# A change to a kernel

A Trainium2 kernel in Tile for eight cores. Each change is traced through the code before it is run; then its result is given, and at the end why.

## The inputs

From the reference program:

~~~python
kernel_name = 'mk_prb_d1_jaxref_r4_431418'
~~~

The reference program's inputs, by name, type and shape, before any split over the cores:

~~~text
L0_attn_hidden_states: bfloat16 [8, 512, 512]
L0_attn_w_q: bfloat16 [512, 512]
L0_attn_w_kv: bfloat16 [64, 512]
L0_attn_w_proj: bfloat16 [512, 512]
L0_attn_b_proj: bfloat16 [512]
L0_ffn_gate_w: bfloat16 [32, 512]
L0_ffn_gate_bias: bfloat16 [32]
L0_ffn_fc1_w: bfloat16 [256, 512]
L0_ffn_fc2_w: bfloat16 [512, 256]
L0_ffn_w1: bfloat16 [32, 256, 256]
L0_ffn_w2: bfloat16 [32, 256, 256]
L0_ffn_shared_up_w: bfloat16 [1024, 512]
L0_ffn_shared_down_w: bfloat16 [512, 1024]
~~~

## The kernel

This version passes the check below.

~~~python
import numpy as np
import ml_dtypes
import concourse.tile as tile
import concourse.bass as bass
from concourse import mybir
from concourse.dve_ops import TENSOR_MUL_SAT, TENSOR_TENSOR_REDUCE_ADD_MIN
from concourse.libnrt import (PhysicalAddress, get_dma_mask_from_physical,
                              logical_to_physical_core_id)
F32 = mybir.dt.float32
BF = mybir.dt.bfloat16
FP16 = mybir.dt.float16
U16 = mybir.dt.uint16
U32 = mybir.dt.uint32
I32 = mybir.dt.int32
AF = mybir.ActivationFunctionType
ALU = mybir.AluOpType
AX = mybir.AxisListType
NBF = ml_dtypes.bfloat16
def input_shard_spec():
    return {"L0_attn_hidden_states": (("core_a", "core_b", "hbm"), None, None)}
def _tables():
    d = 32
    inv = 1.0 / 10000.0 ** (np.arange(0, d, 2, dtype=np.float32) / d)
    t = np.arange(512, dtype=np.float32)
    fr = np.einsum("i,j->ij", t, inv)
    fr = np.concatenate([fr, fr], -1)
    sb = (np.arange(0, d, 2, dtype=np.float32) + 0.4 * d) / (1.4 * d)
    pw = (t - 256) / 128
    sc = sb[None, :] ** pw[:, None]
    sc = np.concatenate([sc, sc], -1)
    sgn = np.concatenate([-np.ones(16), np.ones(16)])[None, :]
    cq, sq = np.cos(fr) * sc, np.sin(fr) * sc * sgn
    ck, sk = np.cos(fr) / sc / 32, np.sin(fr) / sc / 32 * sgn
    tb = np.stack([cq, sq, ck, sk], 1)
    return np.ascontiguousarray(
        tb.reshape(4, 128, 4, 32).transpose(1, 0, 2, 3)).astype(np.float32)
def kernel(tc, ins, outs):
    nc = tc.nc
    x = ins["L0_attn_hidden_states"][0]
    W = {k[3:]: v for k, v in ins.items()}
    of = outs[0].rearrange("b s f -> (b s) f")
    E = mybir.EngineType
    p_ = np.arange(128)
    cb = np.zeros((128, 768), np.float32)
    cb[:, 0:128] = np.eye(128)
    cb[:, 128:256] = p_[:, None] < p_[None, :]
    cb[:, 640:768] = np.triu(np.full((128, 128), -1e30), 1)
    ch = np.zeros((128, 184), np.float16)
    ch[:, 0:16] = np.arange(16)
    ch[:, 16:48] = np.arange(32) - 32
    ch[:, 48:176] = (p_[:, None] % 16 == p_[None, :] % 16)
    ch[:, 176:184] = (p_[:, None] // 16 == np.arange(8)[None, :])
    tb_ = _tables().reshape(128, 512).astype(NBF)
    c16_d = nc.inline_tensor(np.concatenate([cb.astype(NBF).view(np.uint16), tb_.view(np.uint16),
                                             ch.view(np.uint16)], 1), "c16_c")
    cf = np.zeros((128, 4 + 512), np.float32)
    cf[:, 0:4] = p_[:, None] + 128 * np.arange(4)[None, :]
    cf[:, 4:] = _tables().reshape(128, 512)
    cf_d = nc.inline_tensor(cf, "cf_c")
    with tc.sbuf_pool(name="s", bufs=1) as sp, tc.psum_pool(name="pa", bufs=1) as pa:
        def T(shape, dt, name, bufs=1, tag=None):
            return sp.tile(shape, dt, name=name, bufs=bufs, tag=tag or name)
        def PS(name, shape=(128, 512), dt=F32, tag="mm", bufs=None, pool=pa):
            bufs = bufs or {"mm": 2}.get(tag, 1)
            return pool.tile(list(shape), dt, name=name, tag=tag, bufs=bufs)
        man = tc.manual_schedule(engines={E.PE, E.Activation, E.DVE, E.SP, E.Pool})
        man.__enter__()
        def tload(dst, src):
            return nc.sync.dma_start_transpose(out=dst, in_=src)
        def loadT(name, src, cols, **kw):
            t = T([128, cols // 128, src.shape[0]], BF, name, **kw)
            tload(t[:], src)
            return t
        xs = T([128, 4, 512], BF, "xs")
        for b in range(4):
            (nc.sync if b < 2 else nc.scalar).dma_start(out=xs[:, b, :], in_=x[b * 128:(b + 1) * 128, :])
        xT = loadT("xT", x, 512, tag="b4")
        gT = loadT("gT", W["ffn_gate_w"][:, :], 512)
        cct = T([128, 1464], U16, "cct")
        nc.sync.dma_start(out=cct[:], in_=c16_d[:, :])
        cbt = cct[:, 0:768].bitcast(BF)
        tabh = cct[:, 768:1280].bitcast(BF).rearrange("p (b k d) -> p b k d", b=4, k=4)
        cht = cct[:, 1280:1464].bitcast(FP16)
        idn, tri = cbt[:, 0:128], cbt[:, 128:256]
        gbias = T([128, 32], BF, "gbias")
        nc.scalar.dma_start(out=gbias[:],
                            in_=W["ffn_gate_bias"].rearrange("(o e) -> o e", o=1).broadcast_to([128, 32]))
        ones = T([128, 128], BF, "ones")
        nc.vector.memset(ones[:], 1.0)
        warm = T([128, 1], F32, "warm")
        nc.vector.memset(warm[:], 1.0)
        epst = T([128, 2], F32, "epst")
        nc.vector.memset(epst[:, 0:1], 1e-5)
        nc.vector.memset(epst[:, 1:2], 1e-30)
        nc.scalar.preload_act_table_set("natural_log_exp_and_others")
        wkvT = loadT("wkvT", W["attn_w_kv"][:, :], 512)
        cft = T([128, 516], F32, "cft")
        nc.sync.dma_start(out=cft[:], in_=cf_d[:, :])
        tab = cft[:, 4:516].rearrange("p (b k d) -> p b k d", b=4, k=4)
        wqT = loadT("wqT", W["attn_w_q"][:, :], 512)
        fc1T = loadT("fc1T", W["ffn_fc1_w"][:, :], 512)
        upT = loadT("upT", W["ffn_shared_up_w"][:, :], 512)
        w1f = W["ffn_w1"].rearrange("e i l -> (e i) l")
        w2f = W["ffn_w2"].rearrange("e l i -> (e l) i")
        w1T = [[T([128, 2, 1024], BF, f"w1T{g}{i}") for i in range(2)] for g in range(4)]
        w2T = [[T([128, 2, 1024], BF, f"w2T{g}{i}") for i in range(2)] for g in range(4)]
        downT = T([128, 8, 512], BF, "downT", 1, "upT")
        fc2T = T([128, 2, 512], BF, "fc2T", 1, "fc1T")
        bpr = T([128, 512], BF, "bpr")
        def wload():
            for g in range(4):
                for i in range(2):
                    r0 = g * 2048 + i * 1024
                    yield tload(w1T[g][i][:], w1f[r0:r0 + 1024, :])
                    yield tload(w2T[g][i][:], w2f[r0:r0 + 1024, :])
                if g == 1:
                    yield nc.sync.dma_start(out=bpr[:], in_=W["attn_b_proj"].rearrange("(o e) -> o e", o=1)
                                            .broadcast_to([128, 512]))
                    yield tload(downT[:, 0:4, :], W["ffn_shared_down_w"][:, 0:512])
                    yield tload(downT[:, 4:8, :], W["ffn_shared_down_w"][:, 512:1024])
            yield tload(projT[:], W["attn_w_proj"][:, :])
            yield tload(fc2T[:], W["ffn_fc2_w"][:, :])
        wl = wload()
        def wnext(n):
            for _ in range(n):
                next(wl, None)
        wnext(3)
        gsc = T([128, 4, 8], F32, "gsc")
        nc.gpsimd.memset(gsc[:], -1e30)
        g2 = T([128, 4, 8], F32, "g2")
        nc.gpsimd.memset(g2[:], 3e38)
        idx = T([128, 136], U16, "idx")
        nc.gpsimd.memset(idx[:, 128:136], 0)
        idw = T([128, 40], U16, "idw")
        nc.gpsimd.memset(idw[:, 32:40], 0)
        sw = T([128, 2, 4, 128], BF, "sw")
        nc.gpsimd.memset(sw[:], 0.0)
        swT = T([128, 512, 2], BF, "swT")
        cidx = T([128, 4, 40], U16, "cidx")
        nc.gpsimd.memset(cidx[:], 0)
        vaug = T([128, 4, 33], BF, "vaug")
        nc.gpsimd.memset(vaug[:, :, 32:33], 1.0)
        yg = [T([128, 516, 2], BF, f"yg{g}") for g in range(4)]
        for g in range(4):
            nc.gpsimd.memset(yg[g][:], 0.0)
        st = T([128, 4, 6], F32, "st")
        mv = T([128, 4, 2], F32, "mv")
        rs = T([128, 4], F32, "rs")
        xn = T([128, 4, 512], BF, "xn", 1, "xnon")
        xnT = T([128, 4, 512], BF, "xnT")
        for b in range(4):
            nc.vector.bn_stats(out=st[:, b, :], in_=xs[:, b, :])
            nc.vector.bn_aggr(out=mv[:, b, :], in_=st[:, b, :])
        nc.scalar.activation(rs[:], mv[:, :, 1], AF.Ln, bias=epst[:, 0:1])
        nc.scalar.activation(rs[:], rs[:], AF.Exp, scale=-0.5)
        nb = T([128, 4], F32, "nb")
        nc.vector.scalar_tensor_tensor(nb[:], mv[:, :, 0], -1.0, rs[:], op0=ALU.mult, op1=ALU.mult)
        pb1_cm = tc.psum_pool(name="pb1", bufs=1)
        pb1 = pb1_cm.__enter__()
        GA = lambda name, shape, dt=F32: PS(name, shape, dt, tag="ga", bufs=2, pool=pb1)
        pg = GA("pg", (128, 5, 32))
        for c in range(4):
            nc.tensor.matmul(pg[:, 4, :], lhsT=ones[:], rhs=gT[:, c, :], start=(c == 0), stop=False,
                             skip_group_check=True)
        for b in range(4):
            for c in range(4):
                nc.tensor.matmul(pg[:, b, :], lhsT=xT[:, c, b * 128:(b + 1) * 128], rhs=gT[:, c, :],
                                 start=False, stop=(b == 3 and c == 3), skip_group_check=True)
        bce = lambda ap: ap.unsqueeze(2).broadcast_to([128, 4, 32])
        lg = T([128, 4, 32], F32, "lg")
        gs = T([128, 32], F32, "gs")
        tmp = T([128, 4, 32], F32, "tmpg")
        sg = T([128, 4, 32], F32, "sg")
        def normv(b):
            if b < 2:
                nc.scalar.activation(xn[:, b, :], xs[:, b, :], AF.Identity, bias=nb[:, b:b + 1], scale=rs[:, b:b + 1])
            else:
                nc.vector.tensor_scalar(xn[:, b, :], xs[:, b, :], mv[:, b, 0:1], rs[:, b:b + 1],
                                        op0=ALU.subtract, op1=ALU.mult)
        def norm(b):
            if b < 2:
                normv(b)
            pt = PS(f"xt{b}", (128, 4, 128), BF, tag="q", bufs=2, pool=pb1)
            for c in range(4):
                nc.tensor.transpose(pt[:, c, :], xn[:, b, c * 128:(c + 1) * 128], idn)
            return pt
        xt = {}
        for b in (2, 3):
            normv(b)
        for b in range(2):
            xt[b] = norm(b)
        nc.vector.tensor_copy(gs[:], pg[:, 4, :])
        nc.vector.tensor_tensor(tmp[:], gs[:].unsqueeze(1).broadcast_to([128, 4, 32]), bce(mv[:, :, 0]), ALU.mult)
        nc.vector.tensor_tensor(lg[:], pg[:, 0:4, :], tmp[:], ALU.subtract)
        nc.vector.tensor_tensor(lg[:], lg[:], bce(rs[:]), ALU.mult)
        nc.scalar.activation(sg[:], lg[:], AF.Exp, scale=-1.0)
        for b in range(4):
            if b > 1:
                xt[b] = norm(b)
            nc.scalar.copy(xnT[:, :, b * 128:(b + 1) * 128], xt[b][:])
        nc.vector.tensor_scalar(sg[:], sg[:], 1.0, None, op0=ALU.add)
        nc.vector.reciprocal(sg[:], sg[:])
        sb = T([128, 4, 32], F32, "sb")
        nc.vector.tensor_tensor(sb[:], sg[:], gbias[:].unsqueeze(1).broadcast_to([128, 4, 32]), ALU.add)
        hs = T([128, 8, 512], BF, "hs")
        upp = {}
        def up(i, tag, ev=True):
            p = upp[i] = PS(f"up{i}", tag=tag, pool=pa if tag != "pp" else psp)
            for c in range(4):
                nc.tensor.matmul(p[:], lhsT=upT[:, c, i * 128:(i + 1) * 128], rhs=xnT[:, c, :],
                                 start=(c == 0), stop=(c == 3))
            if ev:
                up_out(i)
        def up_out(i):
            p = upp[i]
            if i > 5:
                nc.vector.tensor_scalar(hs[:, i, :], p[:], 0.0, None, op0=ALU.max)
            else:
                nc.scalar.activation(hs[:, i, :], p[:], AF.Relu)
        def sq(i, dve):
            if dve:
                nc.vector.tensor_tensor(hs[:, i, :], hs[:, i, :], hs[:, i, :], ALU.mult)
            else:
                nc.scalar.activation(hs[:, i, :], hs[:, i, :], AF.Square)
        pk = PS("pk", (128, 4, 64), tag="mm")
        for b in range(4):
            for c in range(4):
                nc.tensor.matmul(pk[:, b, :], lhsT=xnT[:, c, b * 128:(b + 1) * 128], rhs=wkvT[:, c, :],
                                 start=(b == 0 and c == 0), stop=(b == 3 and c == 3), skip_group_check=True)
        kf = T([128, 4, 32], F32, "kf")
        nc.scalar.copy(kf[:], pk[:, :, 0:32])
        nc.scalar.copy(vaug[:, :, 0:32], pk[:, :, 32:64])
        pq, qf = {}, {}
        def qproj(b):
            pq[b] = PS(f"pq{b}", tag="q", pool=pb1, bufs=2)
            for c in range(4):
                nc.tensor.matmul(pq[b][:], lhsT=xnT[:, c, b * 128:(b + 1) * 128], rhs=wqT[:, c, :],
                                 start=(c == 0), stop=(c == 3))
            tag = "pb" if b in (0, 3) else "pT"
            qf[b] = T([128, 16, 32], BF if b < 3 else F32, f"qf{b}", 3, tag)
            nc.scalar.copy(qf[b][:].rearrange("p h d -> p (h d)"), pq[b][:])
        qproj(0)
        t8 = T([128, 16, 8], F32, "t8")
        for i in range(16):
            nc.vector.max(t8[:, i, :], sb[:, i // 4, (i % 4) * 8:(i % 4) * 8 + 8])
        t8v = t8[:].rearrange("p (b g) k -> p b g k", b=4)
        nc.vector.tensor_tensor(gsc[:, :, 0:4], t8v[:, :, :, 0], t8v[:, :, :, 1], ALU.add)
        g8 = T([128, 4, 8], F32, "g8")
        for b in range(4):
            nc.vector.max(g8[:, b, :], gsc[:, b, :])
        nc.vector.tensor_copy(g2[:, :, 0:2], g8[:, :, 0:2])
        gm = T([128, 4, 8], F32, "gm")
        for b in range(4):
            nc.vector.match_replace(gm[:, b, :], g2[:, b, :], gsc[:, b, :], -2e30)
        sel = T([128, 4, 4], BF, "sel")
        nc.vector.tensor_scalar(sel[:], gm[:, :, 0:4], -2e30, None, op0=ALU.is_equal)
        pr = GA("pr", (128, 5, 4))
        nc.tensor.matmul(pr[:, 0:4, :], lhsT=tri, rhs=sel[:], start=True, stop=False, skip_group_check=True)
        for b in range(3):
            nc.tensor.matmul(pr[:, b + 1:4, :], lhsT=ones[:],
                             rhs=sel[:, b:b + 1, :].broadcast_to([128, 3 - b, 4]),
                             start=False, stop=False, skip_group_check=True)
        for b in range(4):
            nc.tensor.matmul(pr[:, 4, :], lhsT=ones[:], rhs=sel[:, b, :], start=False, stop=(b == 3),
                             skip_group_check=True)
        qproj(3)
        xlp = T([128, 512, 2], BF, "xlp")
        def xlat(l):
            p = PS(f"xl{l}", tag=f"y{l}")
            for c in range(4):
                nc.tensor.matmul(p[:], lhsT=fc1T[:, c, l * 128:(l + 1) * 128], rhs=xnT[:, c, :],
                                 start=(c == 0), stop=(c == 3))
            nc.scalar.copy(xlp[:, :, l], p[:])
        xlat(0)
        qkT = T([128, 4, 5, 128], BF, "qkT")
        qk = [T([128, 640], BF, f"qk{b}") for b in range(4)]
        k1 = T([128, 2, 4, 32], F32, "k1", 3, "h")
        pl = nc.gpsimd
        pl.tensor_tensor(k1[:, 0], kf[:], tab[:, :, 2, :], ALU.mult)
        pl.tensor_tensor(k1[:, 1, :, 0:16], kf[:, :, 16:32], tab[:, :, 3, 0:16], ALU.mult)
        pl.tensor_tensor(k1[:, 1, :, 16:32], kf[:, :, 0:16], tab[:, :, 3, 16:32], ALU.mult)
        for b in range(4):
            pl.tensor_tensor(qk[b][:, 512:640].rearrange("p (j d) -> p j d", j=4),
                             k1[:, 0, b:b + 1, :].broadcast_to([128, 4, 32]),
                             k1[:, 1, b:b + 1, :].broadcast_to([128, 4, 32]), ALU.add)
        def rotary_ops(b, eng):
            dt, tb = (BF, tabh) if b < 3 else (F32, tab)
            q1 = T([128, 16, 32], dt, f"q1{b}", 3, "t")
            q2 = T([128, 16, 32], dt, f"q2{b}", 3, "h")
            pv = qf[b]
            bc = lambda k, lo, hi: tb[:, b, k, lo:hi].unsqueeze(1).broadcast_to([128, 16, hi - lo])
            yield eng.tensor_tensor(q1[:], pv[:], bc(0, 0, 32), ALU.mult)
            yield eng.tensor_tensor(q2[:, :, 0:16], pv[:, :, 16:32], bc(1, 0, 16), ALU.mult)
            yield eng.tensor_tensor(q2[:, :, 16:32], pv[:, :, 0:16], bc(1, 16, 32), ALU.mult)
            yield eng.tensor_tensor(qk[b][:, 0:512].rearrange("p (h d) -> p h d", d=32), q1[:], q2[:], ALU.add)
        def rotary(b, eng):
            for _ in rotary_ops(b, eng):
                pass
        def flip(b):
            tload(qkT[:, b], qk[b][:])
        rotary(3, nc.gpsimd)
        regs, shp, py, hh = {}, {}, {}, {}
        def load_counts(*engines):
            for en in engines:
                _, regs[en] = nc.values_load_multi_w_load_instructions(
                    cnti[0:1, 0:4], engines=[en], min_val=1, max_val=512,
                    skip_runtime_bounds_check_because="counts of 512 tokens, at least 1")
        def shapes():
            for g in range(4):
                n_pe, n_act, n_dve = regs[E.PE][g], regs[E.Activation][g], regs[E.DVE][g]
                sp1, sp2 = nc.tensor.shape_register(2 * g), nc.tensor.shape_register(2 * g + 1)
                nc.tensor.move_shape([sp1, sp2], [[(1, n_pe)], [(2, n_pe)]])
                sa1, sa2, sa3 = (nc.scalar.shape_register(3 * g + i) for i in range(3))
                nc.scalar.move_shape([sa1, sa2, sa3], [[(1, n_act), (512, 2)], [(1, n_act)], [(2, n_act)]])
                sv = (nc.vector.shape_register(2 * g), nc.vector.shape_register(2 * g + 1))
                nc.vector.move_shape(list(sv), [[(1, n_dve)], [(2, n_dve)]])
                shp[g] = (sp1, sp2, sa1, sa2, sa3, sv)
        msb = T([128, 4, 32], F32, "msb")
        gneg = T([128, 4, 4], F32, "gneg")
        v = T([128, 4, 4], F32, "v")
        m8 = T([128, 4, 8], F32, "m8")
        p16 = T([128, 4, 4], F32, "p16")
        c16 = T([128, 4, 4], F32, "c16")
        mk = T([128, 4, 32], F32, "mk")
        cw = T([128, 4, 32], F32, "cw")
        ws = T([128, 4], F32, "ws")
        b16 = T([128, 16, 32], FP16, "b16", 6, "swb")
        a16 = T([128, 16, 16], FP16, "a16")
        a16r = T([128, 16, 8, 16], FP16, "a16r", 3, "pT")
        nc.vector.tensor_scalar(gneg[:], gm[:, :, 0:4], -2e30, -1e30, op0=ALU.not_equal, op1=ALU.mult)
        nc.vector.tensor_tensor(msb[:].rearrange("p b (g k) -> p b g k", g=4),
                                sb[:].rearrange("p b (g k) -> p b g k", g=4),
                                gneg[:].unsqueeze(3).broadcast_to([128, 4, 4, 8]), ALU.add)
        for b in range(4):
            nc.vector.max(m8[:, b, :], msb[:, b, :])
        nc.vector.scalar_tensor_tensor(v[:], pr[:, 0:4, :], -512.0, sel[:], op0=ALU.add, op1=ALU.mult)
        for b in range(4):
            nc.vector.match_replace(mk[:, b, :], m8[:, b, :], msb[:, b, :], -2e30)
        nc.vector.tensor_scalar(p16[:], v[:], 0.0625, -0.46875, op0=ALU.mult, op1=ALU.add)
        nc.vector.scalar_tensor_tensor(cw[:], mk[:], -2e30, sg[:], op0=ALU.is_equal, op1=ALU.mult)
        nc.vector.tensor_scalar(c16[:], p16[:], 12582912.0, -12582912.0, op0=ALU.add, op1=ALU.add)
        nc.vector.tensor_reduce(ws[:], cw[:], axis=AX.X, op=ALU.add)
        nc.vector.scalar_tensor_tensor(p16[:], c16[:], -16.0, v[:], op0=ALU.mult, op1=ALU.add)
        nc.vector.reciprocal(ws[:], ws[:])
        nc.vector.tensor_tensor(a16[:], cht[:, 0:16].unsqueeze(1).broadcast_to([128, 16, 16]),
                                p16[:].rearrange("p b g -> p (b g)").unsqueeze(2).broadcast_to([128, 16, 16]),
                                ALU.is_equal)
        nc.vector.scalar_tensor_tensor(cw[:], cw[:], 2.5, bce(ws[:]), op0=ALU.mult, op1=ALU.mult)
        nc.scalar.activation(cw[:], cw[:], AF.Ln, bias=epst[:, 1:2])
        for l in range(2):
            nc.scalar.activation(sw[:, l].rearrange("p b (g z) -> p b g z", g=4)[:, :, :, 0:4],
                                 cw[:].rearrange("p b (g a l) -> p b g a l", g=4, l=2)[:, :, :, :, l], AF.Exp, scale=0.5)
        xlat(1)
        nc.vector.tensor_tensor(a16[:].rearrange("p (b g) m -> p b (g m)", b=4),
                                a16[:].rearrange("p (b g) m -> p b (g m)", b=4),
                                cft[:, 0:4].unsqueeze(2).broadcast_to([128, 4, 64]), ALU.mult)
        nc.vector.tensor_tensor(b16[:], cht[:, 16:48].unsqueeze(1).broadcast_to([128, 16, 32]),
                                c16[:].rearrange("p b g -> p (b g)").unsqueeze(2).broadcast_to([128, 16, 32]),
                                ALU.is_equal)
        for i in (0, 8):
            nc.vector.tensor_copy(a16r[:, i:i + 8],
                                  a16[:, i:i + 8, :].unsqueeze(2).broadcast_to([128, 8, 8, 16]))
        cnti = T([128, 4], I32, "cnti")
        nc.vector.tensor_scalar(cnti[:], pr[:, 4, :], 1.0, None, op0=ALU.max)
        xpos = T([128, 4, 4, 8], FP16, "xpos")
        nc.vector.tensor_tensor(xpos[:].rearrange("p g b j -> p b g j"),
                                cht[:, 176:184].unsqueeze(1).unsqueeze(1).broadcast_to([128, 4, 4, 8]),
                                v[:].unsqueeze(3).broadcast_to([128, 4, 4, 8]), ALU.mult)
        pw = [PS(f"pw{l}", (128, 4, 128), BF, tag="mm") for l in range(2)]
        for l in range(2):
            for b in range(4):
                nc.tensor.transpose(pw[l][:, b, :], sw[:, l, b, :], idn)
            (nc.vector.tensor_copy, nc.scalar.copy)[l](swT[:, :, l], pw[l][:].rearrange("p b t -> p (b t)"))
        pi = GA("pi", (128, 128))
        for b in range(4):
            for g in range(4):
                nc.tensor.matmul(pi[:, g * 32:(g + 1) * 32],
                                 lhsT=a16r[:, b * 4 + g].rearrange("p a b -> p (a b)"),
                                 rhs=b16[:, b * 4 + g, :], start=(b == 0 and g == 0), stop=(b == 3 and g == 3),
                                 skip_group_check=True)
        qproj(1)
        qproj(2)
        r0 = rotary_ops(0, nc.vector)
        for g in range(4):
            nc.vector.tensor_copy(idw[32 * g:32 * g + 32, 0:32], pi[32 * g:32 * g + 32, g * 32:(g + 1) * 32])
        nc.vector.tensor_copy(idx[:, 0:128], pi[:])
        for _ in r0:
            pass
        flip(0)
        wnext(1)
        load_counts(E.PE, E.Activation)
        pc = GA("pc", (128, 128))
        nc.tensor.matmul(pc[:], lhsT=cht[:, 48:176], rhs=xpos[:].rearrange("p g b j -> p (g b j)"),
                         start=True, stop=True)
        up(0, "y0")
        up(1, "y1")
        nc.vector.tensor_scalar(cidx[:, :, 0:32], pc[:].rearrange("p (g c) -> p g c", g=4), 512.0, None, op0=ALU.add)
        rotary(1, nc.vector)
        flip(1)
        rotary(2, nc.vector)
        xg = T([128, 4, 516, 2], BF, "xg")
        swg = T([128, 516, 2], BF, "swg")
        nc.gpsimd.indirect_copy(out=swg[:].rearrange("p s l -> p (s l)").bitcast(F32),
                                data=swT[:].rearrange("p s l -> p (s l)").bitcast(F32),
                                idxs=idw[:, 0:33], i_know_this_is_slow=True)
        rw = [swg] + [T([128, 512, 2], BF, f"rw{a}") for a in range(1, 4)]
        for a in range(1, 4):
            nc.sync.dma_start(out=rw[a][0:128:32], in_=swg[a:128:32, 0:512, :])
        flip(2)
        flip(3)
        wnext(1)
        for g in range(4):
            nc.gpsimd.indirect_copy(out=xg[:, g].rearrange("p s l -> p (s l)").bitcast(F32),
                                    data=xlp[:].rearrange("p s l -> p (s l)").bitcast(F32),
                                    idxs=idx[:, g * 32:g * 32 + 33], i_know_this_is_slow=True)
        swb = []
        for g in range(4):
            for a in range(4):
                t = T([128, 512, 2], BF, f"swb{g}{a}", 6, "swb")
                nc.gpsimd.partition_broadcast(t[:].rearrange("p s l -> p (s l)"),
                                              rw[a][32 * g:32 * g + 1, 0:512, :].rearrange("p s l -> p (s l)"))
                swb.append(t)
        nc.gpsimd.tensor_tensor(warm[:], warm[:], warm[:], ALU.add)
        pb1_cm.__exit__(None, None, None)
        projT = T([128, 4, 512], BF, "projT", 1, "xnT")
        ps_cm = tc.psum_pool(name="pb2", bufs=1, reuse_waits="tile")
        psp = ps_cm.__enter__()
        on = T([128, 4, 512], BF, "on", 1, "xnon")
        oT = T([128, 4, 4, 128], BF, "oT", 1, "wqT")
        def scores(*units):
            jobs = []
            for m in units:
                B, j = bs[m // 4], m % 4
                nm = f"s{B.b}_{B.n}_{j}"
                B.ps[j] = PS(nm, tag="y1") if B.late and j == 0 else PS(nm, tag="s", bufs=3, pool=psp)
                jobs.append([(B, j, u) for u in range(B.U)])
            for i in range(4):
                for job in jobs:
                    for B, j, u in job[i:i + 1]:
                        nk = B.nk
                        nc.tensor.matmul(B.ps[j][:, u * nk:(u + 1) * nk],
                                         lhsT=qkT[32 * j:32 * j + 32, B.b, B.n * B.U + u, :],
                                         rhs=qkT[32 * j:32 * j + 32, 0:B.b + 1, 4, :], start=True, stop=True)
        class Batch:
            def __init__(self, b, n):
                self.b, self.n, self.nk = b, n, 128 * (b + 1)
                self.U = {0: 4, 1: 2, 2: 1, 3: 1}[b]
                self.late = b == 2 and n > 0
                self.ps, self.pbs, self.pTs = {}, {}, {}
            def softmax(self, j):
                U, nk = self.U, self.nk
                if self.late:
                    i = (self.n * 4 + j) % 4
                    pb = self.pbs[j] = T([128, 1, nk], BF, f"pb{self.b}{self.n}{j}", 1,
                                         ("w1T10", "w1T11", "w2T00", "w2T01")[i])
                else:
                    if j == 0:
                        self.pb = T([128, U, 4, nk], BF, f"pb{self.b}{self.n}", 3, "pb")
                    pb = self.pb[:, :, j, :]
                ms = []
                for u in range(U):
                    s1 = self.ps[j][:, u * nk:(u + 1) * nk]
                    nmx = T([128, 1], F32, f"nmx{self.b}{self.n}{u}{j}", 8, "nmx")
                    nc.vector.custom_op(TENSOR_TENSOR_REDUCE_ADD_MIN, out=s1, in0=s1,
                                        in1=cbt[:, 768 - nk:768], s0=3e38, s1=-1.0,
                                        accum_out=nmx[:])
                    ms.append((s1, nmx))
                    if u < U - 1:
                        yield
                for u, (s1, nmx) in enumerate(ms):
                    nc.scalar.activation(pb[:, u, :], s1, AF.Exp, bias=nmx[:], scale=-1.0)
            def flip_pe(self, j, eng):
                t = self.pTs[j] = T([128, 3, 128], BF, f"pT{self.b}{self.n}{j}", 1,
                                    ("w2T10", "w2T11", "w1T20", "w1T21")[j])
                p = PS(f"fl{self.b}{self.n}{j}", (128, 3, 128), BF, tag="mm")
                for kb in range(3):
                    nc.tensor.transpose(p[:, kb, :], self.pbs[j][:, 0, kb * 128:(kb + 1) * 128], idn)
                eng(t[:], p[:])
            def flip(self):
                b, n, U = self.b, self.n, self.U
                self.pT = T([128, U * 4, b + 1, 128], BF, f"pT{b}{n}", 3, "pT")
                nc.sync.dma_start_transpose(out=self.pT[:].rearrange("p h k q -> p (h k) q"),
                                            in_=self.pb[:].rearrange("p u j k -> p (u j k)"))
            def av(self, w=0, heads=None):
                b, n, U = self.b, self.n, self.U
                u0, u1 = 2 * w, min(2 * w + 2, U)
                nh = 4 * (u1 - u0)
                heads = range(nh) if heads is None else heads
                if heads[0] == 0:
                    self.po = PS(f"po{b}{n}{w}", (128, nh, 33), tag="pp", pool=psp)
                po = self.po
                for h in heads:
                    for kb in range(b + 1):
                        nc.tensor.matmul(po[:, h, :], lhsT=self.pTs[h][:, kb, :] if self.late
                                         else self.pT[:, u0 * 4 + h, kb, :], rhs=vaug[:, kb, :],
                                         start=(h == 0 and kb == 0), stop=(h == nh - 1 and kb == b),
                                         skip_group_check=True)
            def av_out(self, w=0):
                b, n, U, po = self.b, self.n, self.U, self.po
                u0, u1 = 2 * w, min(2 * w + 2, U)
                nh = 4 * (u1 - u0)
                rc = T([128, 8], F32, f"rc{b}{n}{w}", 2, "rc")
                nc.vector.reciprocal(rc[:, 0:nh], po[:, :, 32])
                h0 = (n * U + u0) * 4
                nc.vector.tensor_tensor(
                    on[:, b, h0 * 32:(h0 + nh) * 32].rearrange("p (h d) -> p h d", d=32), po[:, :, 0:32],
                    rc[:, 0:nh].unsqueeze(2).broadcast_to([128, nh, 32]), ALU.mult)
            def out_t(self, cs):
                b = self.b
                pt = self.pt = PS(f"ot{b}{self.n}", (128, 4, 128), BF, tag="pp", pool=psp)
                for c in cs:
                    nc.tensor.transpose(pt[:, c, :], on[:, b, c * 128:(c + 1) * 128], idn)
            def out_c(self, cs):
                nc.scalar.copy(oT[:, self.b, cs[0]:cs[-1] + 1], self.pt[:, cs[0]:cs[-1] + 1, :])
        def ffn1(x_):
            g, e = divmod(x_, 8)
            sp1, sp2, sa1, sa2, sa3, sv = shp[g]
            o = (e % 4) * 256
            t = T([128, 2, 512], BF, f"t{x_}", 3, "t")
            h = hh[x_] = T([128, 2, 512], BF, f"h{x_}", 3, "h")
            for i in range(2):
                if i:
                    yield
                p = PS(f"u{x_}{i}")
                for l in range(2):
                    nc.tensor.matmul(p[:].shape_from_register(sp1),
                                     lhsT=w1T[g][e // 4][:, l, o + i * 128:o + i * 128 + 128],
                                     rhs=xg[:, g, 0:512, l].shape_from_register(sp2),
                                     start=(l == 0), stop=(l == 1))
                nc.vector.custom_op(TENSOR_MUL_SAT, out=t[:, i, :].shape_from_register(sv[0]),
                                    in0=p[:].shape_from_register(sv[0]),
                                    in1=swb[4 * g + e // 2][:, 0:512, e % 2].shape_from_register(sv[1]),
                                    s0=3e38, s1=0.0)
            nc.scalar.activation(h[:].shape_from_register(sa1), t[:].shape_from_register(sa1), AF.Square)
        def ffn2(x_):
            g, e = divmod(x_, 8)
            sp1, sp2, sa1, sa2, sa3, sv = shp[g]
            o = (e % 4) * 256
            if e == 0:
                py[g] = [PS(f"py{g}{l}", tag=f"y{l}") for l in range(2)]
            for l in range(2):
                for i in range(2):
                    nc.tensor.matmul(py[g][l][:].shape_from_register(sp1),
                                     lhsT=w2T[g][e // 4][:, i, o + l * 128:o + l * 128 + 128],
                                     rhs=hh[x_][:, i, :].shape_from_register(sp1),
                                     start=(e == 0 and i == 0), stop=(e == 7 and i == 1))
        def yout(g):
            sp1, sp2, sa1, sa2, sa3, sv = shp[g]
            nc.scalar.activation(yg[g][:, 0:512, 0].shape_from_register(sa3),
                                 py[g][0][:].shape_from_register(sa2), AF.Copy)
            if g < 3:
                nc.scalar.activation(yg[g][:, 0:512, 1].shape_from_register(sa3),
                                     py[g][1][:].shape_from_register(sa2), AF.Copy)
            else:
                nc.vector.tensor_copy(yg[g][:, 0:512, 1].shape_from_register(sv[1]),
                                      py[g][1][:].shape_from_register(sv[0]))
        acc = [T([128, 2, 512], F32, f"acc{i}", 1, f"w1T0{i}") for i in range(2)]
        dn = {}
        def down(b, half):
            if half == 0:
                dn[b] = PS(f"dn{b}", tag="pp", pool=psp) if b != 2 else PS("out2", tag="y0")
            p = dn[b]
            for c in range(4 * half, 4 * half + 4):
                nc.tensor.matmul(p[:], lhsT=hs[:, c, b * 128:(b + 1) * 128], rhs=downT[:, c, :],
                                 start=(c == 0), stop=(c == 7 and b != 2))
        def down_out(b):
            nc.vector.tensor_tensor(acc[b // 2][:, b % 2, :], dn[b][:], xs[:, b, :], ALU.add)
        def bias(b):
            nc.gpsimd.tensor_tensor(acc[b // 2][:, b % 2, :], acc[b // 2][:, b % 2, :], bpr[:], ALU.add)
        yab = T([128, 2, 516, 2], BF, "yab", 1, "b4")
        ylT = T([128, 512, 2], BF, "ylT", 1, "xlp")
        def gather(g):
            nc.gpsimd.indirect_copy(out=yab[:, g % 2].rearrange("p s l -> p (s l)").bitcast(F32),
                                    data=yg[g][:].rearrange("p s l -> p (s l)").bitcast(F32),
                                    idxs=cidx[:, g, 0:33], i_know_this_is_slow=True)
        def join(g):
            a = yab[:, 0, 0:512, :] if g == 1 else ylT[:]
            (nc.vector if g > 1 else nc.gpsimd).tensor_tensor(ylT[:], a, yab[:, g % 2, 0:512, :], ALU.add)
        outp = {}
        def proj(b, cs=range(4), stop=False):
            if b not in outp:
                outp[b] = PS(f"out{b}", tag="mm")
            for c in cs:
                nc.tensor.matmul(outp[b][:], lhsT=oT[:, b, c, :], rhs=projT[:, c, :], start=(c == 0 and b != 2),
                                 stop=stop)
        tok = T([128, 1], F32, "tok")
        gath = [nc.dram_tensor(f"gath{b}", [8, 128, 512], BF) for b in range(4)]
        order = (0, 1, 3, 2)
        def fc2(b, stop=True):
            for c in range(2):
                nc.tensor.matmul(outp[b][:], lhsT=ylT[:, b * 128:(b + 1) * 128, c], rhs=fc2T[:, c, :],
                                 start=False, stop=(stop and c == 1))
        def finish(b):
            nc.vector.tensor_tensor(xs[:, b, :], outp[b][:], xs[:, b, :] if b == 2 else acc[b // 2][:, b % 2, :],
                                    ALU.add)
            nc.sync.dma_start(out=of[b * 128:(b + 1) * 128, :], in_=xs[:, b, :])
        bs = [Batch(0, 0)] + [Batch(1, n) for n in range(2)] + [Batch(2, n) for n in range(4)] + \
             [Batch(3, n) for n in range(4)]
        ALL = (0, 1, 2, 3)
        def flip_late(m):
            bs[m // 4].flip_pe(m % 4, nc.vector.tensor_copy if m % 2 or m > 25 else nc.scalar.copy)
        def step(m, k, mid=None):
            B, j = (-1, -1) if m is None else divmod(m, 4)
            sm = iter(()) if m is None else bs[B].softmax(j)
            f1 = iter(()) if k is None else ffn1(k)
            next(sm, None)
            if mid is not None:
                mid()
            next(f1, None)
            for _ in sm:
                pass
            for _ in f1:
                pass
            if j == 3 and not bs[B].late:
                bs[B].flip()
        scores(0, 1)
        up(2, "mm", False)
        step(0, None)
        up_out(2)
        up(3, "mm")
        up(4, "y0")
        scores(2, 3)
        step(1, None)
        load_counts(E.DVE)
        shapes()
        up(5, "y1")
        up(6, "pp", False)
        up(7, "y0", False)
        step(2, None)
        step(3, None)
        up_out(6)
        up_out(7)
        scores(28, 4)
        wnext(2)
        pe_, out_ = {}, {}
        for i, k in enumerate((14, 15, 19, 20, 23, 24)):
            pe_[k] = (lambda i=i: down((0, 1, 3)[i // 2], i % 2))
            if i % 2:
                out_[k + 1] = (lambda i=i: down_out((0, 1, 3)[i // 2]))
        def plan_av(k, B, w=0):
            pe_[k] = lambda: bs[B].av(w)
            out_[k + 1] = lambda: bs[B].av_out(w)
        plan_av(4, 0, 0)
        plan_av(6, 0, 1)
        pe_[8] = lambda: bs[0].out_t(ALL)
        out_[9] = lambda: bs[0].out_c(ALL)
        plan_av(10, 7)
        plan_av(17, 1)
        plan_av(21, 8)
        plan_av(26, 9)
        for k in range(32):
            c = k // 4
            m = (28 + 2 * c, 4 + c, 29 + 2 * c, None)[k % 4]
            early = k % 8 == 1 and k > 1
            if early:
                ffn2(k - 2)
                yout(k // 8 - 1)
            step(m, k, out_.get(k))
            if k == 0:
                scores(29)
            if m is None:
                if k < 31:
                    scores(30 + 2 * c, 5 + c, 31 + 2 * c)
                else:
                    scores(12, 13, 14)
                if k in (7, 11):
                    for i in range(k - 7, k - 3):
                        sq(i, i % 2 == 1)
            if k in pe_:
                pe_[k]()
            if k > 1 and not early:
                ffn2(k - 2)
            if k % 2 == 1:
                wnext(1)
            if k == 20:
                gather(0)
                gather(1)
                join(1)
                bias(0)
            if k == 28:
                gather(2)
                bias(1)
                bias(3)
        wnext(30)
        A, C = {}, {}
        def at(d, m, *fs):
            d.setdefault(m, []).extend(fs)
        at(A, 16, lambda: finish(0), lambda: bs[2].out_c(ALL))
        at(C, 16, lambda: bs[10].av(), lambda: proj(1), lambda: fc2(1))
        at(A, 17, lambda: bs[10].av_out())
        at(C, 17, lambda: bs[10].out_t(ALL))
        at(A, 18, lambda: bs[10].out_c(ALL), lambda: finish(1))
        at(C, 18, lambda: proj(3), lambda: fc2(3))
        at(C, 19, lambda: bs[3].av())
        at(A, 20, lambda: bs[3].av_out(), lambda: finish(3))
        at(C, 20, lambda: bs[3].out_t((0,)))
        at(A, 21, lambda: bs[3].out_c((0,)))
        at(C, 21, lambda: out2())
        at(C, 22, lambda: bs[4].av())
        at(A, 23, lambda: bs[4].av_out())
        at(C, 23, lambda: proj(2, (0,)))
        at(C, 24, lambda: bs[4].out_t((1,)))
        at(A, 25, lambda: bs[4].out_c((1,)))
        at(C, 26, lambda: bs[5].av(), lambda: proj(2, (1,)))
        at(A, 27, lambda: bs[5].av_out())
        def out2():
            outp[2] = dn[2]
            nc.tensor.matmul(outp[2][:], lhsT=ones[0:1, :], rhs=bpr[0:1, :], start=False, stop=False)
            fc2(2, False)
        ffn2(30)
        step(12, None)
        step(13, None)
        join(2)
        ffn2(31)
        yout(3)
        gather(3)
        nc.gpsimd.memset(tok[:], 0.0)
        scores(15, 16)
        step(14, None)
        step(15, None)
        proj(0)
        scores(17, 18)
        bs[2].av()
        join(3)
        bs[2].av_out()
        down(2, 0)
        down(2, 1)
        fc2(0)
        bs[2].out_t(ALL)
        for m in range(16, 28):
            step(m, None)
            for f in A.get(m, ()):
                f()
            if m > 17:
                flip_late(m - 2)
            if m % 2 == 1 and m < 26:
                scores(*range(m + 2, min(m + 4, 28)))
            for f in C.get(m, ()):
                f()
        flip_late(26)
        bs[5].out_t((2,))
        bs[5].out_c((2,))
        flip_late(27)
        bs[6].av(0, (0, 1, 2))
        proj(2, (2,))
        bs[6].av(0, (3,))
        bs[6].av_out()
        bs[6].out_t((3,))
        bs[6].out_c((3,))
        proj(2, (3,), True)
        finish(2)
        ps_cm.__exit__(None, None, None)
        man.__exit__(None, None, None)
        with tc.collective(replica_groups=[list(range(8))], shared_outs=[g[:] for g in gath] + [tok[:]], sems=4) as cc:
            for arm in tc.SwitchCoreId([mybir.EngineType.Pool], n=512):
                rank = arm.logical % 8
                root = logical_to_physical_core_id(arm.logical - rank, arm.node_id_4 & 1, trn_type="TRN2")
                if rank:
                    pad = PhysicalAddress.from_phys(root, node_id=arm.node_id_4)
                    mask = get_dma_mask_from_physical(arm.pa.phys, root)
                    for b in order:
                        cc.remote_dma(gath[b][rank], xs[:, b, :], remote_sem=cc.sems[b],
                                      pid=pad.pnc, routing_id=pad.rid, dma_engine_mask=mask)
                else:
                    tot = 0
                    cc.wait_entry_barrier(synchronizes=[g[:] for g in gath])
                    for r in range(1, 8):
                        ph = logical_to_physical_core_id(arm.logical + r, arm.node_id_4 & 1, trn_type="TRN2")
                        tot += bin(get_dma_mask_from_physical(ph, root)).count("1")
                    for b in order:
                        cc.wait_inc(cc.sems[b], tot, acquire=[gath[b][:]])
                        nc.gpsimd.dma_start(out=outs[0][1:8, b * 128:(b + 1) * 128, :], in_=gath[b][1:8])
~~~

## The check

Each version is built for the chip and then run in the instruction-level simulator with its race detector on. The run must end, and the outputs must be finite and agree with the reference within bounds. A version can fail by a data race, a semaphore race, a deadlock, NaN or inf, wrong values, a read of memory that it has not written, or a refusal by the build. The simulator fills memory that was never written with NaN and refuses most reads of bytes that still belong to an earlier tile. Tile gives a tile its slot at its first write; tiles of one tag take their slots in the order in which the code first writes them, while other ready work may be reordered; a deadlock over slots is found when the kernel is built. The race detector takes semaphore waits and drains, with what follows from them, as order. Queue order serves between TensorE's matmuls and transposes, except in the row-tile case below; on another engine it does not order a compute instruction's write after an earlier compute instruction's read, whatever the distance. It also counts as data races, when nothing orders them, two engines on one PSUM bank and 32-partition quadrant, reads included; two matmuls from different row tiles of one tiling mode into one bank and quadrant; and two Pool instructions in which different Q7 cores both read or both write the same 16 partitions, the cores being counted from each operand's start partition. A wait on an engine's compute instruction covers its earlier compute instructions. Most reads of SBUF or PSUM bytes last written under another tensor's name are refused, padding included.

## Change 1, to the kernel above

~~~diff
--- before.py
+++ after.py
@@ -471,7 +471,8 @@
                     nc.scalar.activation(pb[:, u, :], s1, AF.Exp, bias=nmx[:], scale=-1.0)
             def flip_pe(self, j, eng):
                 t = self.pTs[j] = T([128, 3, 128], BF, f"pT{self.b}{self.n}{j}", 1,
-                                    ("w2T10", "w2T11", "w1T20", "w1T21")[j])
+                                    ("w2T10", "w2T11", "w1T20", "w1T21", "w2T20", "w2T21", "w1T30", "w1T31")[
+                                                 (self.n * 4 + j) % 8])
                 p = PS(f"fl{self.b}{self.n}{j}", (128, 3, 128), BF, tag="mm")
                 for kb in range(3):
                     nc.tensor.transpose(p[:, kb, :], self.pbs[j][:, 0, kb * 128:(kb + 1) * 128], idn)
@@ -682,27 +683,6 @@
                 bias(1)
                 bias(3)
         wnext(30)
-        A, C = {}, {}
-        def at(d, m, *fs):
-            d.setdefault(m, []).extend(fs)
-        at(A, 16, lambda: finish(0), lambda: bs[2].out_c(ALL))
-        at(C, 16, lambda: bs[10].av(), lambda: proj(1), lambda: fc2(1))
-        at(A, 17, lambda: bs[10].av_out())
-        at(C, 17, lambda: bs[10].out_t(ALL))
-        at(A, 18, lambda: bs[10].out_c(ALL), lambda: finish(1))
-        at(C, 18, lambda: proj(3), lambda: fc2(3))
-        at(C, 19, lambda: bs[3].av())
-        at(A, 20, lambda: bs[3].av_out(), lambda: finish(3))
-        at(C, 20, lambda: bs[3].out_t((0,)))
-        at(A, 21, lambda: bs[3].out_c((0,)))
-        at(C, 21, lambda: out2())
-        at(C, 22, lambda: bs[4].av())
-        at(A, 23, lambda: bs[4].av_out())
-        at(C, 23, lambda: proj(2, (0,)))
-        at(C, 24, lambda: bs[4].out_t((1,)))
-        at(A, 25, lambda: bs[4].out_c((1,)))
-        at(C, 26, lambda: bs[5].av(), lambda: proj(2, (1,)))
-        at(A, 27, lambda: bs[5].av_out())
         def out2():
             outp[2] = dn[2]
             nc.tensor.matmul(outp[2][:], lhsT=ones[0:1, :], rhs=bpr[0:1, :], start=False, stop=False)
@@ -723,21 +703,63 @@
         bs[2].av()
         join(3)
         bs[2].av_out()
-        down(2, 0)
-        down(2, 1)
         fc2(0)
         bs[2].out_t(ALL)
-        for m in range(16, 28):
-            step(m, None)
-            for f in A.get(m, ()):
-                f()
-            if m > 17:
-                flip_late(m - 2)
-            if m % 2 == 1 and m < 26:
-                scores(*range(m + 2, min(m + 4, 28)))
-            for f in C.get(m, ()):
-                f()
+        step(16, None)
+        down(2, 0)
+        step(17, None)
+        bs[2].out_c(ALL)
+        scores(19, 20)
+        flip_late(16)
+        down(2, 1)
+        step(18, None)
+        finish(0)
+        bs[10].av()
+        flip_late(17)
+        proj(1)
+        step(19, None)
+        bs[10].av_out()
+        scores(21, 22)
+        flip_late(18)
+        fc2(1)
+        bs[10].out_t(ALL)
+        step(20, None)
+        finish(1)
+        bs[10].out_c(ALL)
+        flip_late(19)
+        step(21, None)
+        scores(23, 24)
+        flip_late(20)
+        bs[3].av()
+        proj(3)
+        step(22, None)
+        bs[3].av_out()
+        flip_late(21)
+        fc2(3)
+        bs[3].out_t((0,))
+        step(23, None)
+        bs[3].out_c((0,))
+        scores(25, 26)
+        flip_late(22)
+        bs[4].av()
+        step(24, None)
+        bs[4].av_out()
+        finish(3)
+        flip_late(23)
+        out2()
+        step(25, None)
+        scores(27)
+        bs[4].out_t((1,))
+        flip_late(24)
+        step(26, None)
+        bs[4].out_c((1,))
+        flip_late(25)
+        bs[5].av()
+        proj(2, (0,))
+        step(27, None)
+        bs[5].av_out()
         flip_late(26)
+        proj(2, (1,))
         bs[5].out_t((2,))
         bs[5].out_c((2,))
         flip_late(27)
~~~

### Trace

1. The diff, hunk by hunk.
   - Hunk 1: `flip_pe` chooses its SBUF tag from eight names by `(self.n * 4 + j) % 8`, where it had four names by `j`.
   - Hunk 2: the tables `A`, `C` and helper `at` go.
   - Hunk 3: the loop over m = 16..27 is unrolled by hand. `down(2, 0)` and `down(2, 1)` (bank y0) move later, and `finish`, `proj`, `fc2`, `av`, `out_t`, `out_c`, `flip_late` and `out2` change places. PSUM tags touched: mm (2), s (3), pp (1), y0, y1.

2. Completeness of the unrolled list.
   - Steps 16 to 27 each occur once.
   - `flip_late` has 16 to 27, the last two from kept lines.
   - Scores: 17, 18 come from the kept line, then (19,20), (21,22), (23,24), (25,26), (27).
   - `finish` has 0, 1, 3 and the kept 2. `fc2` has 0, 1, 3 and 2 inside `out2`.
   - `proj(2, ...)` covers chunks 0, 1, 2, 3. `av`/`av_out` pairs: bs[10], [3], [4], [5], [6].
   - No printed line still uses `A`, `C` or `at`. Nothing is dropped.

3. The new pT tags. `late` means b = 2 and n = 1, 2, 3.
   - n=1 gives indices 4..7: w2T20, w2T21, w1T30, w1T31.
   - n=2 gives 8..11 mod 8 = 0..3: w2T10, w2T11, w1T20, w1T21.
   - n=3 gives 12..15 mod 8 = 4..7 again.

   The tile is [128, 3, 128] BF, 768 bytes per partition, in slots of [128, 2, 1024] BF, 4096 bytes, so no space is added.

4. Are weights still being read in the newly used slots? `ffn2` reads w2T2x for x_ = 16..23. `ffn1` reads w1T3x for x_ = 24..31, the last at k = 31. Both precede `flip_late(16)` in PE program order, and the weight loads have ended by `wnext(30)`. The copy `eng(t[:], p[:])` waits only on earlier matmuls. `ffn2(30)` and `ffn2(31)` read w2T3x, which is not in the list.

5. Is a pT overwritten while still needed? bs[6] reuses bs[4]'s four slots. `bs[4].av()` stands after `flip_late(22)`, and `flip_late(24)` comes after step 25. So the old reads come first in program order, and the tile release gives the copy its wait. bs[5] has its own four slots, so `flip_late(20)` to `flip_late(22)` before `bs[4].av()` disturb nothing. The change removes a wait that the old tags imposed here.

6. The late pb tiles: w1T10, w1T11, w2T00, w2T01 by j, one buffer each. Step 20 rewrites the slot of m=16, so the transposes of `flip_late(16)` must precede it; they do, after step 17.
   - 21 needs flip 17 (after step 18).
   - 22 needs flip 18 (after step 19).
   - 23 needs flip 19 (after step 20).
   - 24 needs flip 20 (after step 21).
   - 25 needs 21, 26 needs 22, 27 needs 23: each is printed earlier.

   No cycle comes from these slots.

7. The s and y1 banks. Before step 16 the live tiles are 17 and 18 in s and 16 in y1. After step 17 `scores(19, 20)` gives 18, 19 in s and 20 in y1, whose tile 16 step 16 consumed. Middle: after step 21, `scores(23, 24)` gives 22, 23 in s and 24 in y1, after step 20. Last: `scores(27)` leaves 26, 27. At most three s tiles are live. Row tiles of different j that reuse an s bank are separated by the Activation engine's `AF.Exp` read of the older tile; y1 always holds j = 0.

8. The single pp bank, in order: bs[2] `out_t`, `out_c` after step 17; bs[10] `av`, `av_out` after step 19; bs[10] `out_t`, `out_c` after step 20; bs[3] `av` after `flip_late(20)`, `av_out` after step 22; bs[3] `out_t`, `out_c` after step 23; bs[4] `av`, `av_out`, then `out_t` after `scores(27)`, `out_c`; bs[5] `av`, `av_out`, then its `out_t`. Every evacuation is written before the next allocation, so PE never waits on a later instruction.

9. The two mm banks, where `out{b}` is held long. out0 is held from `proj(0)` to `finish(0)`; fl16 takes the other slot. `finish(0)` precedes fl17. out1 is held from `proj(1)` to `finish(1)`; only fl18 falls between, in the slot that fl17's copy frees. fl19 follows `finish(1)`. out3 is held from `proj(3)` to `finish(3)`, after step 24; fl21 and fl22 fall between.

   Question: could fl22 be bound to out3's bank? With strict alternation it would be, and PE would wait on `finish(3)`, which stands on DVE behind `bs[4].av_out()`, whose matmuls follow fl22 on PE: a cycle. But slots come from a free pool at first write, so fl22 takes the one freed by fl21's copy. One held tile plus one transient fits two slots. fl23 follows `finish(3)`.

10. Bank y0. `yout(3)` reads py[3][0] before `down(2, 0)` allocates "out2". `down(2, 1)` continues it with `start=(c == 0)` false for c = 4..7. `out2()` follows both and sets `outp[2] = dn[2]` before `proj(2, (0,))`, which therefore allocates no new tile; it does not start, by `start=(c == 0 and b != 2)`. The Trainium skill's PSUM page says a starting matmul clears written bits over its whole bank and quadrants; no other group starts in this bank while it is open. The interleaved scores and flips use other banks.

11. Operands written before use.
   - `proj(1)` reads oT[:, 1], from `bs[2].out_c(ALL)` after step 17.
   - `proj(3)` reads oT[:, 3], from `bs[10].out_c(ALL)` after step 20; `bs[10].av_out()` precedes its `out_t`.
   - `proj(2, (0,))` follows `bs[3].out_c((0,))`; `proj(2, (1,))` follows `bs[4].out_c((1,))`.
   - bs[4].av needs flips 16..19, all earlier. bs[5].av follows flip 25 and needs 20..23. bs[6].av follows flip 27.
   - `fc2(1)` and `fc2(3)` follow `join(3)`.
   - `finish(b)` follows `fc2(b)`. The acc tiles with bias for b = 0, 1, 3 were complete in the main loop.

12. Weighing. Removing the tables removes no explicit wait: the semaphores are derived from tile accesses, and the order 0, 1, 3, 2 of `finish` is kept. New operands keep their engines and memories. The riskiest place is fl22 beside the held out3, closed by `eng(t[:], p[:])` of fl21 freeing the other mm slot. The riskiest new SBUF access is bs[6]'s pT over bs[4]'s, closed by `bs[4].av()` standing before `flip_late(24)`. The forecast is a pass, with deadlock over mm the remaining doubt.

Verdict before the run: it passes the check (chance of passing: 80 in 100).

### Result

The version passed the check.

## Why change 1 passed

A near version deadlocked:

~~~text
concourse.bass_interp.DeadlockException: Deadlock detected!
Tile pT220_1765 (needed by I-1770, InstTensorCopy from kernel.py::478) is waiting for a slot of tag 'w2T10' of pool 's' (bufs=1); all of that tag's slots are held by pT210_1676.
Tile fl221_1797 (needed by I-1798, InstMatmult from kernel.py::477) is waiting for a slot of tag 'mm' of pool 'pa' (bufs=2); all of that tag's slots are held by fl220_1766, out3_1784.
If the tiles on a line above must be live at the same time, raise bufs= for their tag or give some of them another tag.
[cut]
~~~

From that version to this one:

~~~diff
--- before.py
+++ after.py
@@ -472,5 +472,6 @@
             def flip_pe(self, j, eng):
                 t = self.pTs[j] = T([128, 3, 128], BF, f"pT{self.b}{self.n}{j}", 1,
-                                    ("w2T10", "w2T11", "w1T20", "w1T21")[j])
+                                    ("w2T10", "w2T11", "w1T20", "w1T21", "w2T20", "w2T21", "w1T30", "w1T31")[
+                                                 (self.n * 4 + j) % 8])
                 p = PS(f"fl{self.b}{self.n}{j}", (128, 3, 128), BF, tag="mm")
                 for kb in range(3):
~~~

The change could most easily have broken where `flip_late(20)` starts bs[5]'s pT tiles before `bs[4].av()` has read bs[4]'s. With the near version's four tags, `("w2T10", "w2T11", "w1T20", "w1T21")[j]`, pT220 needs the slot of 'w2T10' that pT210 holds.

The message shows the rest of the knot: fl220 cannot be copied out, so it keeps one 'mm' slot, out3 holds the other, and fl221 finds none. The printed order closes the cycle: the reads that free pT210 are `bs[4].av()`, written after `flip_late(22)`, so PE stands at fl221's transposes before it reaches them; `finish(3)`, which would free out3, is written later still.

The index `(self.n * 4 + j) % 8` removes the first wait. bs[4] takes entries 4 to 7, bs[5] entries 0 to 3, so fl220 is copied out at once and its bank serves fl221. bs[6] returns to entries 4 to 7, but `flip_late(24)` follows `bs[4].av()`, and its copies have only earlier reads to wait for.

The deciding rule comes from the message and the code: a tile's first write waits for a slot of its tag, and, where no other slot of the tag comes free, the old tile's last read must not stand, in an engine's order, behind anything that waits on that write. The kernel before the change also wrote `flip_late(20)` before `bs[4].av()` with four tags and passed, because no other transposes stood between them on PE.

On a chip. No chip run of this version is shown, and a pass in the simulator leaves that open.

The trace in hindsight. The forecast was right. Step 5 decided it: it saw that the old tags "imposed" a wait that bs[5]'s own four slots remove, though it did not call that wait a deadlock. Step 9 supplied the other half, one held `out` tile plus one transient in two 'mm' slots; its open doubt about fl22 beside out3 is settled by the build of this version. The live tiles in step 7 are as the code gives them, and its "At most three s tiles are live" is only a loose bound, since at most two late ones are live there, such as 18 and 19 after step 17. No step rested on left-out lines.

To carry over. When tiles are first written earlier relative to the reads of the previous tile of their tag, check that each one's slot is freed by an instruction written before it, or by one that its engine reaches without waiting on that write, and count PSUM slots held by long accumulations alongside transients that wait on such copies.
